# A change to a kernel

A Trainium2 kernel in raw Bass. Each change is traced through the code before it is run; then its result is given, and at the end why.

## The kernel

This version passes the check below. Parts that the changes do not touch are left out, as marked.

~~~python
from contextlib import ExitStack
import concourse.bass as bass
from concourse import mybir
ALU = mybir.AluOpType
ACT = mybir.ActivationFunctionType
AX = mybir.AxisListType
F32 = mybir.dt.float32
F32R = mybir.dt.float32r
BF16 = mybir.dt.bfloat16
P = 128
EPS_CONV_LN = 1e-6
EPS_TOKEN_LN = 1e-5
EPS_BN = 1e-5
MASKED = -3.0e38
FRONT = {
    3: [("residual", 0)], 4: [("center", 0), ("residual", 1)], 5: [("center", 1)],
    6: [("var", 0)], 7: [("var", 1)], 8: [("conv1", 0)], 9: [("conv1", 1)],
    10: [("norm", 0)], 11: [("norm", 1)], 12: [("conv2", 0)], 13: [("conv2", 1)],
    15: [("center2", 0)], 16: [("center2", 1)], 17: [("var2", 0)], 18: [("var2", 1)],
    20: [("norm2", 0)], 21: [("norm2", 1)], 22: [("gate", 0)],
    23: [("split", 0), ("back", 0)], 24: [("split", 1)], 25: [("route", 0)],
    26: [("split", 2), ("route", 1)], 28: [("route", 2)], 29: [("route", 3)],
}
TURN = 3
TAIL = {1: [("split", 3), ("dispatch", 0)], 2: [("back", 1)]}
STAGE_STEPS = ("center", "var", "conv1", "norm", "conv2", "center2", "var2", "norm2", "gate", "split", "route")
def metaformer_kernel(nc, x, w1, gamma1, beta1, mean1, var1, w2, gamma2, beta2, mean2, var2,
                      gate_w, gate_b, ffn_w1, ffn_w2, ffn_w3, out):
    B, C, H, W = x.shape
    E, D, HID = ffn_w1.shape
    _, _, KH, KW = w1.shape
    HW = H * W
    PAIRS = B // 2
    CW = 512
    CH = HW // CW
    ROWS = CW // W
    TPC = CW // P
    TILES = CH * TPC
    GROUPS = 2 * CH
    EP = E // 2
    SLOTS = GROUPS * EP
    UNITS = 2 * SLOTS
    ADDS = GROUPS * (EP - 1)
    TAPS = [(i, j) for i in range(KH) for j in range(KW)]
# ... lines 45 to 47 left out
    with ExitStack() as ctx:
        def sb(name, shape, dt):
            return ctx.enter_context(nc.sbuf_tensor(name, shape, dt))
        def bank(name, dt=F32, cols=CW):
            return ctx.enter_context(nc.psum_tensor(name, [P, cols], dt))
        def sem(name):
            return ctx.enter_context(nc.semaphore(name))
# ... lines 55 to 69 left out
        up_raw = sb("up_raw", [P, 2, E, HID], F32)
        up_hi = sb("up_hi", [P, 2, E, HID], F32R)
        up_lo = sb("up_lo", [P, 2, E, HID], F32R)
        down_w = sb("down_w", [P, E, D], F32)
        warm = sb("warm", [P, 2], F32)
        start = sb("start", [P, 11], F32)
        x_in = sb("x_in", [P, HW], F32)
        xc = sb("xc", [P, HW], F32)
        sq = sb("sq", [P, HW], F32)
        var_eps = sb("var_eps", [P, 2, CH, TPC, 2], F32)
        rstd_wide = sb("rstd_wide", [P, CH, 2 * TPC, C], F32)
        ones = sb("ones", [P, 2], F32)
        minus_half = sb("minus_half", [P, 2 * TPC], F32)
        rstd = sb("rstd", [P, 2, CH, TPC, 2], F32)
# ... lines 84 to 96 left out
        top = sb("top", [P, 8, 2 * TILES], F32)
        disp = sb("disp", [P, TILES, 2, E], F32)
        act_s = [sb(f"act_s{i}", [P, CW], F32) for i in range(2)]
        hidden = [sb(f"hidden{i}", [P, CW], F32) for i in range(4)]
        weighted = [sb(f"weighted{i}", [P, TPC, 2, D], F32) for i in range(2)]
        acc = [sb(f"acc{i}", [P, TPC, 2, D], F32) for i in range(2)]
        ffn = sb("ffn", [P, TILES, 2, D], F32)
        out_sb = [sb(f"out_sb{i}", [P, CW], F32) for i in range(CH)]
        up1 = [bank(f"up1_{i}") for i in range(2)]
        up2 = [bank(f"up2_{i}") for i in range(2)]
        down = [bank(f"down_{i}") for i in range(2)]
# ... lines 108 to 110 left out
        up_in = sem("up_in")
        x_loaded = sem("x_loaded")
        stored = [sem(f"stored{c}") for c in range(CH)]
        pool_made = sem("pool_made")
        dve_made = sem("dve_made")
        taps_signed = sem("taps_signed")
        taps_turned = sem("taps_turned")
        hi_made = sem("hi_made")
        weights_made = sem("weights_made")
        center_ready, center_read = sem("center_ready"), sem("center_read")
        var_ready, var_read = sem("var_ready"), sem("var_read")
        conv1_ready, conv1_read = sem("conv1_ready"), sem("conv1_read")
        conv2_ready, conv2_read = sem("conv2_ready"), sem("conv2_read")
# ... lines 124 to 129 left out
        rstd_ready, rstd2_ready = sem("rstd_ready"), sem("rstd2_ready")
        powed = sem("powed")
# ... lines 132 to 141 left out
        route_link = sem("route_link")
        up1_ready = sem("up1_ready")
        up2_ready = sem("up2_ready")
        silu_done = sem("silu_done")
        hidden_done = sem("hidden_done")
        down_done = sem("down_done")
        weighted_done = sem("weighted_done")
        added = sem("added")
        ffn_done = sem("ffn_done")
        block = ctx.enter_context(nc.Block())
        def turned(eng, front, slot, finish):
            front()
            for k in range(TURN):
                slot(k, 0, 0, False)
            if PAIRS > 1:
                with eng.Fori(0, PAIRS - 1) as p:
                    for k in range(TURN, SLOTS):
                        slot(k, p, p + 1, True)
                    for k in range(TURN):
                        slot(k, p + 1, p + 1, True)
            for k in range(TURN, SLOTS):
                slot(k, PAIRS - 1, 0, False)
            finish()
        def steps_of(k, looped):
            if k < TURN:
                return TAIL.get(k, []) if looped else []
            return [s for s in FRONT.get(k, []) if looped or s[0] in ("residual", "back")]
        def cols(c):
            return slice(c * CW, (c + 1) * CW)
        @block.sync
        def _(sp):
            sp.dma_start(x_in[:, :], x_pairs[0]).then_inc(x_loaded, 16)
            sp.dma_start(conv_raw[0:C, :], w1.rearrange("o c i j -> o (c i j)")).then_inc(conv_in, 16)
            sp.dma_start(conv_raw[C:P, :], w2.rearrange("o c i j -> o (c i j)")).then_inc(conv_in, 16)
            for m, w in enumerate((ffn_w1, ffn_w2)):
                for half in range(2):
                    sp.dma_start(up_raw[half * D:(half + 1) * D, m, :, :],
                                 w.rearrange("e d h -> d e h")).then_inc(up_in, 16)
            sp.dma_start(down_w[:, :, :], ffn_w3.rearrange("e h d -> h e d")).then_inc(up_in, 16)
            def store(c, p):
                sp.wait_ge(back_read[c], p + 2)
                sp.dma_start(out_pairs[p, :, cols(c)], out_sb[c][:, :]).then_inc(stored[c], 16)
            def load(q):
                sp.wait_ge(x2_ready, CH * q)
                sp.dma_start(x_in[:, :], x_pairs[q]).then_inc(x_loaded, 16)
            load(1)
            with sp.Fori(0, PAIRS - 2) as p:
                load(p + 2)
                for c in range(CH):
                    store(c, p)
            for p in range(PAIRS - 2, PAIRS):
                for c in range(CH):
                    store(c, p)
            for c in range(CH):
                sp.wait_ge(stored[c], 16 * PAIRS + 16)
        @block.gpsimd
        def _(pool):
# ... lines 199 to 211 left out
            for half in range(2):
                pool.wait_ge(pool_made, 8 + 2 * half)
                pool.dma_start(gate_mat[half * D:(half + 1) * D, half, :], gate_w).then_inc(consts_in, 16)
                pool.memset(mean_mat[half * C:(half + 1) * C, half * C:(half + 1) * C], 1.0 / C)\
                    .then_inc(pool_made, 1)
                pool.memset(mean_col[half * C:(half + 1) * C, half:half + 1], 1.0 / C).then_inc(pool_made, 1)
            pool.dma_start(gate_bias[:, :], gate_b.partition_broadcast(P)).then_inc(consts_in, 16)
            pool.wait_ge(pool_made, 12)
            pool.affine_select(out=ident[:, :], in_=ident[:, :], compare_op=ALU.not_equal, fill=1.0,
                               base=0, pattern=[[-1, P]], channel_multiplier=1).then_inc(pool_made, 1)
            pool.wait_ge(consts_in, 16 * 19)
            pool.wait_ge(dve_made, 7)
            pool.tensor_tensor(bn_tmp[:, :, 0:1], bn_tmp[:, :, 0:1],
                               minus_half[:, 0:2].unsqueeze(2), ALU.pow).then_inc(pool_made, 1)
            def step(name, c, p, q):
                if name in ("var", "var2"):
                    n = 0 if name == "var" else 1
                    pool.wait_ge((var_read, var2_read)[n], CH * q + c + 1)
                    pool.tensor_tensor(rstd[:, n, c, :, :], var_eps[:, n, c, :, :],
                                       minus_half[:, :].rearrange("p (t a) -> p t a", a=2), ALU.pow).then_inc(powed, 1)
                    pool.wait_ge(powed, 2 * CH * q + CH * n + c + 1)
                    pool.tensor_tensor(rstd_wide[:, c, :, :],
                                       rstd[:, n, c, :, :].rearrange("p t a -> p (t a)").unsqueeze(2)
                                       .to_broadcast([P, 2 * TPC, C]),
                                       ones[:, 0:1].unsqueeze(2).to_broadcast([P, 2 * TPC, C]), ALU.mult)\
                        .then_inc((rstd_ready, rstd2_ready)[n], 1)
                elif name == "conv2":
                    pool.wait_ge(x2_kept, CH * q)
                    pool.wait_ge(relu_ready, CH * q + c + 1)
                    pool.tensor_tensor(x2[:, cols(c)], x_in[:, cols(c)], bn_sum[:, cols(c)], ALU.add)\
                        .then_inc(x2_ready, 1)
            def front():
                for name in STAGE_STEPS:
                    for c in range(CH):
                        step(name, c, 0, 0)
            def slot(k, p, q, looped):
                group, ep = k // EP, k % EP
                if ep > 0:
                    n = (EP - 1) * group + ep - 1
                    pool.wait_ge(weighted_done, SLOTS * p + k + 3)
                    if ep > 1:
                        pool.wait_ge(added, ADDS * p + n + 2)
                    pool.tensor_tensor(acc[group % 2][:, :, :, :], acc[group % 2][:, :, :, :],
                                       weighted[n % 2][:, :, :, :], ALU.add).then_inc(added, 1)
                if ep == EP - 1:
                    chunk, image = group // 2, group % 2
                    pool.wait_ge(back_ready[chunk], p + 1)
                    pool.wait_ge(added, ADDS * p + (EP - 1) * (group + 1) + 2)
                    pool.tensor_tensor(ffn[:, chunk * TPC:(chunk + 1) * TPC, image, :],
                                       acc[group % 2][:, :, 0, :], acc[group % 2][:, :, 1, :], ALU.add)\
                        .then_inc(ffn_done, 1)
                for name, c in steps_of(k, looped):
                    step(name, c, p - 1 if (name, c) == ("back", 1) else p, q)
            turned(pool, front, slot, lambda: None)
        @block.scalar
        def _(act):
            act.wait_ge(dve_made, 1)
            act.activation(warm[:, 1:2], warm[:, 0:1], ACT.Silu).then_inc(silu_done, 2)
            act.wait_ge(dve_made, 11)
            act.wait_ge(conv_in, 32)
            for half in range(2):
                act.activation(conv_sign[:, :, half, :],
                               conv_raw[:, :].rearrange("p (c t) -> p t c", t=len(TAPS)), ACT.Sign)\
                    .then_inc(taps_signed, 1)
            def make_hi():
                act.wait_ge(up_in, 16 * 5)
                for m in range(2):
                    act.activation(up_hi[:, m, :, :], up_raw[:, m, :, :], ACT.Copy).then_inc(hi_made, 1)
            def step(name, c, p, q):
                if name == "residual":
                    act.wait_ge(back_read[c], p + 1)
                    act.wait_ge(x2_ready, CH * (p + 1))
                    act.activation(x2_keep[:, cols(c)], x2[:, cols(c)], ACT.Copy).then_inc(x2_kept, 1)
                elif name == "center":
                    act.wait_ge(center_ready, CH * q + c + 1)
                    act.wait_ge(xn_ready, CH * q)
                    act.activation(sq[:, cols(c)], misc[c][:, :], ACT.Square)
                    act.activation(sign1[:, c * ROWS:(c + 1) * ROWS, 1:W + 1],
                                   misc[c][:, :].rearrange("p (h w) -> p h w", w=W), ACT.Sign)
                    act.activation(xc[:, cols(c)], misc[c][:, :], ACT.Copy).then_inc(center_read, 1)
                elif name == "conv2":
                    act.wait_ge(conv2_read, CH * q + c + 1)
                    act.activation(bn_sum[:, cols(c)], bn_sum[:, cols(c)], ACT.Relu, bias=bn[:, 1, 1:2])\
                        .then_inc(relu_ready, 1)
                elif name == "center2":
                    act.wait_ge(center2_ready, CH * q + c + 1)
                    act.activation(sq[:, cols(c)], misc[c][:, :], ACT.Square)
                    act.activation(xc[:, cols(c)], misc[c][:, :], ACT.Copy).then_inc(center2_read, 1)
                elif name == "split":
                    chunk, image = c // 2, c % 2
                    rows = slice(image * D, (image + 1) * D)
                    act.wait_ge(xn_ready, CH * (q + 1))
                    if not isinstance(q, int) or q > 0:
                        act.wait_ge(up2_ready, UNITS * q - UNITS + 2 * EP * (c + 1))
                    act.activation(xs[rows, c, :], xn[rows, cols(chunk)], ACT.Copy).then_inc(xs_hi_ready, 1)
                elif name == "route" and c == 1:
                    act.wait_ge(gap_ready, q + 1)
                    act.activation(top[:, 5, :], top[:, 4, :], ACT.Tanh, scale=0.5).then_inc(tanh_ready, 1)
            def front():
                for name in STAGE_STEPS:
                    for c in range(4 if name in ("split", "route") else CH):
                        step(name, c, 0, 0)
                    if name == "conv1":
                        make_hi()
            def slot(k, p, q, looped):
                for u in (2 * k, 2 * k + 1):
                    act.wait_ge(up1_ready, UNITS * p + u + 1)
                    act.wait_ge(hidden_done, UNITS * p + u + 1)
                    act.activation(act_s[u % 2][:, :], up1[u % 2][:, :], ACT.Silu).then_inc(silu_done, 1)
                for name, c in steps_of(k, looped):
                    step(name, c, p - 1 if (name, c) == ("back", 1) else p, q)
            turned(act, front, slot, lambda: None)
        @block.tensor
        def _(pe):
            pe.wait_ge(pool_made, 13)
            pe.wait_ge(dve_made, 6)
            def transpose_taps():
                pe.wait_ge(taps_signed, 2)
                turned_taps = misc[1][:, :].bitcast(BF16)
                for t in range(len(TAPS)):
                    last = pe.transpose(turned_taps[:, t * P:(t + 1) * P],
                                        conv_sign[:, t, :, :].rearrange("p a c -> p (a c)"), ident_b[:, :])
                last.then_inc(taps_turned, 1)
            def conv(c, which, image):
                for t, (i, j) in enumerate(TAPS):
                    last = pe.matmul(misc[c][:, :], conv_w[:, which, t, :],
                                     image[:, c * ROWS + i:(c + 1) * ROWS + i, j:j + W],
                                     start=(t == 0), stop=(t == len(TAPS) - 1))
                return last
            def step(name, c, p, q):
                if name == "center":
                    pe.wait_ge(x_loaded, 16 * (q + 1))
                    pe.wait_ge(gate_read, q)
                    if not isinstance(q, int):
                        pe.wait_ge(back_read[c], p + 1)
                    pe.matmul(misc[c][:, :], center_mat[:, :], x_in[:, cols(c)], start=True, stop=True)\
                        .then_inc(center_ready, 1)
                elif name in ("var", "var2"):
                    n = 0 if name == "var" else 1
                    pe.wait_ge((center_read, center2_read)[n], CH * q + c + 1)
                    for t in range(TPC):
                        last = pe.matmul(misc[c][:, 2 * t:2 * t + 2],
                                         sq[:, c * CW + t * P:c * CW + (t + 1) * P], mean_col[:, :],
                                         start=True, stop=True)
                    last.then_inc((var_ready, var2_ready)[n], 1)
                elif name in ("norm", "norm2"):
                    n = 0 if name == "norm" else 1
                    pe.wait_ge((conv1_read, var2_read)[n], CH * q + c + 1)
                    pe.wait_ge((rstd_ready, rstd2_ready)[n], CH * q + c + 1)
                    for t in range(TPC):
                        last = pe.transpose(misc[c][:, t * P:(t + 1) * P],
                                            rstd_wide[:, c, 2 * t:2 * t + 2, :].rearrange("p a c -> p (a c)"),
                                            ident[:, :])
                    last.then_inc((norm_ready, norm2_ready)[n], 1)
                elif name == "conv1":
                    pe.wait_ge(var_read, CH * q + c + 1)
                    pe.wait_ge(center_read, CH * (q + 1))
                    conv(c, 0, sign1).then_inc(conv1_ready, 1)
                elif name == "conv2":
                    pe.wait_ge(conv1_read, CH * (q + 1))
                    pe.wait_ge(x_ln_ready, CH * q + c + 1)
                    conv(c, 1, sign2).then_inc(conv2_ready, 1)
                elif name == "center2":
                    pe.wait_ge(conv2_read, CH * q + c + 1)
                    pe.wait_ge(x2_ready, CH * q + c + 1)
                    pe.matmul(misc[c][:, :], center_mat[:, :], x2[:, cols(c)], start=True, stop=True)\
                        .then_inc(center2_ready, 1)
                elif name == "gate" and c == 0:
                    pe.wait_ge(xn_ready, CH * (q + 1))
                    for j in range(TILES):
                        last = pe.matmul(misc[0][:, j * 2 * E:(j + 1) * 2 * E], xn[:, j * P:(j + 1) * P],
                                         gate_mat[:, :, :].rearrange("p a e -> p (a e)"), start=True, stop=True)
                    last.then_inc(gate_ready, 1)
                elif name == "back":
                    pe.wait_ge(ffn_done, GROUPS * p + 2 * (c + 1) + 2)
                    if c == 0:
                        pe.wait_ge(gate_read, q + 1 if not isinstance(q, int) else PAIRS)
                    else:
                        pe.wait_ge(xn_ready, CH * (q + 1) if not isinstance(q, int) else CH * PAIRS)
                    for t in range(TPC):
                        last = pe.transpose(misc[c][:, t * P:(t + 1) * P],
                                            ffn[:, c * TPC + t, :, :].rearrange("p a d -> p (a d)"), ident[:, :])
                    last.then_inc(back_ready[c], 1)
            def front():
                for name in STAGE_STEPS:
                    for c in range(CH):
                        step(name, c, 0, 0)
                    if name == "center":
                        pe.wait_ge(center_read, CH)
                        transpose_taps()
                        pe.wait_ge(weights_made, 1)
            def down_product(u, p):
                k, e = u // 2, u % E
                pe.wait_ge(hidden_done, UNITS * p + u + 3)
                if u % 2 == 0:
                    pe.wait_ge(weighted_done, SLOTS * p + k + 1)
                for t in range(TPC):
                    last = pe.matmul(down[k % 2][:, (2 * t + u % 2) * D:(2 * t + u % 2 + 1) * D],
                                     hidden[u % 4][:, t * P:(t + 1) * P], down_w[:, e, :],
                                     start=True, stop=True)
                last.then_inc(down_done, 1)
            def slot(k, p, q, looped):
                group = k // EP
                if k == 0 and isinstance(p, int):
                    pe.wait_ge(weights_made, 3)
                if k % EP == 0:
                    pe.wait_ge(xs_ready, GROUPS * p + group + 1)
                for u in (2 * k, 2 * k + 1):
                    e = u % E
                    for m, (banks, free, ready) in enumerate(((up1, silu_done, up1_ready),
                                                              (up2, hidden_done, up2_ready))):
                        pe.wait_ge(free, UNITS * p + u + 1)
                        pe.matmul(banks[u % 2][:, :], up_hi[:, m, e, :], xs[:, group, :], start=True, stop=False)
                        pe.matmul(banks[u % 2][:, :], up_lo[:, m, e, :], xs[:, group, :], start=False, stop=True)\
                            .then_inc(ready, 1)
                    if u >= 2:
                        down_product(u - 2, p)
                    elif not isinstance(p, int):
                        down_product(u - 2 + UNITS, p - 1)
                for name, c in steps_of(k, looped):
                    step(name, c, p - 1 if (name, c) == ("back", 1) else p, q)
            def finish():
                for u in (UNITS - 2, UNITS - 1):
                    down_product(u, PAIRS - 1)
                step("back", 1, PAIRS - 1, 0)
            turned(pe, front, slot, finish)
        @block.vector
        def _(dve):
            dve.memset(warm[:, :], 0.0).then_inc(dve_made, 1)
            dve.memset(sign1[:, :, :], 0.0).then_inc(dve_made, 1)
            dve.memset(sign2[:, :, :], 0.0).then_inc(dve_made, 1)
            for i, (free, count) in enumerate(((hidden_done, 2), (down_done, 4), (added, 2),
                                               (weighted_done, 2), (ffn_done, 2),
                                               (back_ready[0], 1), (back_ready[1], 1), (back_read[0], 1),
                                               (back_read[1], 1), (stored[0], 16), (stored[1], 16))):
                dve.memset(start[:, i:i + 1], 0.0).then_inc(free, count)
            dve.wait_ge(pool_made, 13)
            dve.tensor_copy(ident_b[:, :], ident[:, :]).then_inc(dve_made, 1)
            dve.tensor_tensor(center_mat[:, :], ident[:, :], mean_mat[:, :], ALU.subtract).then_inc(dve_made, 1)
            dve.tensor_copy(first_rank[:, :], rank_int[:, :]).then_inc(dve_made, 1)
            dve.wait_ge(consts_in, 16 * 19)
            raw = bn_raw[:, :].rearrange("p (k v) -> p k v", k=2)
            dve.tensor_scalar(bn_tmp[:, :, 0:1], raw[:, :, 3:4], EPS_BN, None, ALU.add).then_inc(dve_made, 1)
            dve.wait_ge(pool_made, 14)
            dve.tensor_tensor(bn[:, :, 0:1], bn_tmp[:, :, 0:1], raw[:, :, 0:1], ALU.mult).then_inc(dve_made, 1)
# ... lines 457 to 462 left out
            def place_taps():
                dve.wait_ge(taps_turned, 1)
                turned_taps = misc[1][:, :].bitcast(BF16)[:, 0:len(TAPS) * P]
                turned_taps = turned_taps.rearrange("p (t k o) -> p t k o", t=len(TAPS), k=2)
                for half in range(2):
                    rows = slice(half * C, (half + 1) * C)
                    for k in range(2):
                        last = dve.tensor_copy(conv_w[rows, k, :, rows], turned_taps[rows, :, k, :])
                last.then_inc(weights_made, 1)
            def make_lo():
                for m in range(2):
                    dve.wait_ge(hi_made, m + 1)
                    dve.tensor_tensor(up_lo[:, m, :, :], up_raw[:, m, :, :], up_hi[:, m, :, :].bitcast(F32),
                                      ALU.subtract).then_inc(weights_made, 1)
            LINKS = 15
            def spread(a):
                return a.unsqueeze(2).to_broadcast([P, 2 * TILES, E])
            def ranks():
                return first_rank[:, :].unsqueeze(1).to_broadcast([P, 2 * TILES, E])
            def pick_first(values, best, pick, q, at):
                dve.tensor_reduce(best, values, AX.X, ALU.max).then_inc(route_link, 1)
                dve.wait_ge(route_link, LINKS * q + at)
                dve.tensor_tensor(match[:, :, :], values, spread(best), ALU.is_equal).then_inc(route_link, 1)
                dve.wait_ge(route_link, LINKS * q + at + 1)
                dve.tensor_tensor(key[:, :, :], match[:, :, :], ranks(), ALU.mult).then_inc(route_link, 1)
                dve.wait_ge(route_link, LINKS * q + at + 2)
                dve.tensor_reduce(top[:, 7, :], key[:, :, :], AX.X, ALU.max).then_inc(route_link, 1)
                dve.wait_ge(route_link, LINKS * q + at + 3)
                dve.tensor_tensor(pick[:, :, :], key[:, :, :], spread(top[:, 7, :]), ALU.is_equal).then_inc(route_link, 1)
            def step(name, c, p, q):
# ... lines 493 to 534 left out
                elif name == "route" and c == 1:
                    dve.wait_ge(route_link, LINKS * q + 5)
                    dve.scalar_tensor_tensor(out=logits[:, :, :], in0=pick1[:, :, :], scalar=MASKED,
                                             in1=logits[:, :, :], op0=ALU.mult, op1=ALU.add)\
                        .then_inc(route_link, 1)
                    dve.wait_ge(route_link, LINKS * q + 6)
                    pick_first(logits[:, :, :], top[:, 1, :], pick2, q, 7)
                    dve.tensor_tensor(top[:, 4, :], top[:, 0, :], top[:, 1, :], ALU.subtract).then_inc(gap_ready, 1)
                elif name == "route" and c == 2:
                    dve.wait_ge(tanh_ready, q + 1)
                    dve.tensor_scalar(top[:, 2, :], top[:, 5, :], 0.5, 0.5, ALU.mult, ALU.add).then_inc(route_link, 1)
                    dve.tensor_scalar(top[:, 3, :], top[:, 5, :], -0.5, 0.5, ALU.mult, ALU.add)\
                        .then_inc(route_link, 1)
                elif name == "route" and c == 3:
                    dve.wait_ge(route_link, LINKS * q + 13)
                    dve.tensor_tensor(pick1[:, :, :], pick1[:, :, :], spread(top[:, 2, :]), ALU.mult)\
                        .then_inc(route_link, 1)
                    dve.tensor_tensor(pick2[:, :, :], pick2[:, :, :], spread(top[:, 3, :]), ALU.mult)\
                        .then_inc(route_link, 1)
                elif name == "dispatch":
                    dve.wait_ge(route_link, LINKS * q + LINKS)
                    dve.wait_ge(weighted_done, SLOTS * q + 2)
                    dve.tensor_tensor(disp[:, :, :, :].rearrange("p t a e -> p (t a) e"), pick1[:, :, :],
                                      pick2[:, :, :], ALU.add).then_inc(disp_done, 1)
# ... lines 559 to 564 left out
            def front():
                for name in STAGE_STEPS:
                    for c in range(4 if name in ("split", "route") else CH):
                        step(name, c, 0, 0)
                    if name == "center":
                        place_taps()
                    if name == "conv1":
                        make_lo()
                step("dispatch", 0, 0, 0)
            def weigh(k, p):
                group, ep = k // EP, k % EP
                chunk, image = group // 2, group % 2
                dve.wait_ge(down_done, UNITS * p + 2 * k + 6)
                weights = disp[:, chunk * TPC:(chunk + 1) * TPC, image, 2 * ep:2 * ep + 2]
                weights = weights.unsqueeze(3).to_broadcast([P, TPC, 2, D])
                if k == 0:
                    dve.wait_ge(disp_done, p + 1)
                if ep == 0:
                    dve.wait_ge(ffn_done, GROUPS * p + group + 1)
                    dst = acc[group % 2]
                else:
                    n = (EP - 1) * group + ep - 1
                    dve.wait_ge(added, ADDS * p + n + 1)
                    dst = weighted[n % 2]
                dve.tensor_tensor(dst[:, :, :, :], down[k % 2][:, :].rearrange("p (t a d) -> p t a d", a=2, d=D),
                                  weights, ALU.mult).then_inc(weighted_done, 1)
            def slot(k, p, q, looped):
                for u in (2 * k, 2 * k + 1):
                    dve.wait_ge(silu_done, UNITS * p + u + 3)
                    dve.wait_ge(up2_ready, UNITS * p + u + 1)
                    dve.wait_ge(down_done, UNITS * p + u + 1)
                    dve.tensor_tensor(hidden[u % 4][:, :], act_s[u % 2][:, :], up2[u % 2][:, :], ALU.mult)\
                        .then_inc(hidden_done, 1)
                for name, c in steps_of(k, looped):
                    if name == "split" and c == 3 or name == "dispatch":
                        continue
                    step(name, c, p - 1 if (name, c) == ("back", 1) else p, q)
                if k == 0 and not isinstance(p, int):
                    weigh(SLOTS - 1, p - 1)
                elif k > 0:
                    if k == 1 and looped:
                        step("split", 3, p, q)
                        step("dispatch", 0, p, q)
                    weigh(k - 1, p)
            def finish():
                weigh(SLOTS - 1, PAIRS - 1)
                step("back", 1, PAIRS - 1, 0)
            turned(dve, front, slot, finish)
_INS = ["x", "L0_conv_w1", "L0_conv_gamma1", "L0_conv_beta1", "L0_conv_mean1", "L0_conv_var1",
        "L0_conv_w2", "L0_conv_gamma2", "L0_conv_beta2", "L0_conv_mean2", "L0_conv_var2",
        "L0_ffn_gate_w", "L0_ffn_gate_b", "L0_ffn_w1", "L0_ffn_w2", "L0_ffn_w3"]
def kernel(**inputs):
# ... lines 617 to 622 left out
    for name in _INS:
        a = _np.ascontiguousarray(inputs[name])
        arrays[f"in_{name}"] = a
        args.append(nc.dram_tensor(f"in_{name}", a.shape, _mybir.dt.from_np(a.dtype), kind="ExternalInput").ap())
    shape = arrays["in_x"].shape
    args.append(nc.dram_tensor("out_0", shape, _mybir.dt.float32, kind="ExternalOutput").ap())
# ... lines 629 to 632 left out
~~~

## The check

Each version is built for the chip and then run in the instruction-level simulator with its race detector on. The run must end, and the outputs must be finite and agree with the reference within bounds. A version can fail by a data race, a semaphore race, a deadlock, NaN or inf, wrong values, a read of memory that it has not written, or a refusal by the build. The simulator fills memory that was never written with NaN and refuses most reads of bytes that still belong to an earlier tile.

## Change 1, to the kernel above

~~~diff
--- before.py
+++ after.py
@@ -7,22 +7,31 @@
 F32 = mybir.dt.float32
 F32R = mybir.dt.float32r
 BF16 = mybir.dt.bfloat16
+F16 = mybir.dt.float16
+U32 = mybir.dt.uint32
 P = 128
 EPS_CONV_LN = 1e-6
 EPS_TOKEN_LN = 1e-5
 EPS_BN = 1e-5
 MASKED = -3.0e38
+LEAST_WEIGHT = 2.0 ** -30
+EXPONENT_BITS = 0x7F800000
 FRONT = {
-    3: [("residual", 0)], 4: [("center", 0), ("residual", 1)], 5: [("center", 1)],
-    6: [("var", 0)], 7: [("var", 1)], 8: [("conv1", 0)], 9: [("conv1", 1)],
-    10: [("norm", 0)], 11: [("norm", 1)], 12: [("conv2", 0)], 13: [("conv2", 1)],
-    15: [("center2", 0)], 16: [("center2", 1)], 17: [("var2", 0)], 18: [("var2", 1)],
-    20: [("norm2", 0)], 21: [("norm2", 1)], 22: [("gate", 0)],
-    23: [("split", 0), ("back", 0)], 24: [("split", 1)], 25: [("route", 0)],
-    26: [("split", 2), ("route", 1)], 28: [("route", 2)], 29: [("route", 3)],
+    5: [("residual", 0), ("center", 0)], 6: [("residual", 1), ("center", 1)],
+    7: [("var", 0)], 8: [("var", 1)], 9: [("conv1", 0)], 10: [("conv1", 1)],
+    11: [("norm", 0)], 12: [("norm", 1)], 13: [("conv2", 0)], 14: [("conv2", 1)],
+    16: [("center2", 0)], 17: [("center2", 1)], 18: [("var2", 0)], 19: [("var2", 1)],
+    21: [("norm2", 0)], 22: [("norm2", 1)], 23: [("gate", 0)],
+    24: [("split", 0), ("back", 0)], 25: [("split", 1)], 26: [("route", 0)],
+    27: [("split", 2), ("route", 1)], 29: [("route", 2)], 30: [("route", 3)],
 }
-TURN = 3
-TAIL = {1: [("split", 3), ("dispatch", 0)], 2: [("back", 1)]}
+TURN = 5
+TAIL = {1: [("split", 3)], 4: [("back", 1)]}
+HI_LAG = 1
+LO_LAG = 2
+DOWN_LAG = 4
+WEIGH_LAG = 3
+RING = 8
 STAGE_STEPS = ("center", "var", "conv1", "norm", "conv2", "center2", "var2", "norm2", "gate", "split", "route")
 def metaformer_kernel(nc, x, w1, gamma1, beta1, mean1, var1, w2, gamma2, beta2, mean2, var2,
                       gate_w, gate_b, ffn_w1, ffn_w2, ffn_w3, out):
@@ -70,9 +79,15 @@
         up_raw = sb("up_raw", [P, 2, E, HID], F32)
         up_hi = sb("up_hi", [P, 2, E, HID], F32R)
         up_lo = sb("up_lo", [P, 2, E, HID], F32R)
-        down_w = sb("down_w", [P, E, D], F32)
+        down_raw = sb("down_raw", [P, E, D], F32)
+        down_hi = sb("down_hi", [P, E, D], F16)
+        down_lo = sb("down_lo", [P, E, D], F16)
+        largest = sb("largest", [P, 3], F32)
+        largest_all = sb("largest_all", [P, 3], F32)
+        scales = sb("scales", [P, 2], F32)
+        unscale = sb("unscale", [P, 3], F32)
         warm = sb("warm", [P, 2], F32)
-        start = sb("start", [P, 11], F32)
+        start = sb("start", [P, 13], F32)
         x_in = sb("x_in", [P, HW], F32)
         xc = sb("xc", [P, HW], F32)
         sq = sb("sq", [P, HW], F32)
@@ -98,6 +113,8 @@
         disp = sb("disp", [P, TILES, 2, E], F32)
         act_s = [sb(f"act_s{i}", [P, CW], F32) for i in range(2)]
         hidden = [sb(f"hidden{i}", [P, CW], F32) for i in range(4)]
+        hidden_hi = [sb(f"hidden_hi{i}", [P, CW], F16) for i in range(RING)]
+        hidden_lo = [sb(f"hidden_lo{i}", [P, CW], F16) for i in range(RING)]
         weighted = [sb(f"weighted{i}", [P, TPC, 2, D], F32) for i in range(2)]
         acc = [sb(f"acc{i}", [P, TPC, 2, D], F32) for i in range(2)]
         ffn = sb("ffn", [P, TILES, 2, D], F32)
@@ -117,6 +134,8 @@
         taps_turned = sem("taps_turned")
         hi_made = sem("hi_made")
         weights_made = sem("weights_made")
+        WM_LARGEST, WM_W2, WM_UP, WM_ALL = 4, 13, 15, 18
+        reduced = sem("reduced")
         center_ready, center_read = sem("center_ready"), sem("center_read")
         var_ready, var_read = sem("var_ready"), sem("var_read")
         conv1_ready, conv1_read = sem("conv1_ready"), sem("conv1_read")
@@ -144,6 +163,8 @@
         up2_ready = sem("up2_ready")
         silu_done = sem("silu_done")
         hidden_done = sem("hidden_done")
+        hi_done = sem("hi_done")
+        lo_done = [sem(f"lo_done{i}") for i in range(2)]
         down_done = sem("down_done")
         weighted_done = sem("weighted_done")
         added = sem("added")
@@ -166,6 +187,10 @@
             if k < TURN:
                 return TAIL.get(k, []) if looped else []
             return [s for s in FRONT.get(k, []) if looped or s[0] in ("residual", "back")]
+        def before(n, lag, total, p):
+            if n >= lag:
+                return n - lag, p
+            return None if isinstance(p, int) else (n - lag + total, p - 1)
         def cols(c):
             return slice(c * CW, (c + 1) * CW)
         @block.sync
@@ -177,7 +202,7 @@
                 for half in range(2):
                     sp.dma_start(up_raw[half * D:(half + 1) * D, m, :, :],
                                  w.rearrange("e d h -> d e h")).then_inc(up_in, 16)
-            sp.dma_start(down_w[:, :, :], ffn_w3.rearrange("e h d -> h e d")).then_inc(up_in, 16)
+            sp.dma_start(down_raw[:, :, :], ffn_w3.rearrange("e h d -> h e d")).then_inc(up_in, 16)
             def store(c, p):
                 sp.wait_ge(back_read[c], p + 2)
                 sp.dma_start(out_pairs[p, :, cols(c)], out_sb[c][:, :]).then_inc(stored[c], 16)
@@ -220,6 +245,7 @@
             pool.affine_select(out=ident[:, :], in_=ident[:, :], compare_op=ALU.not_equal, fill=1.0,
                                base=0, pattern=[[-1, P]], channel_multiplier=1).then_inc(pool_made, 1)
             pool.wait_ge(consts_in, 16 * 19)
+            pool.wait_ge(pool_made, 13)
             pool.wait_ge(dve_made, 7)
             pool.tensor_tensor(bn_tmp[:, :, 0:1], bn_tmp[:, :, 0:1],
                                minus_half[:, 0:2].unsqueeze(2), ALU.pow).then_inc(pool_made, 1)
@@ -229,12 +255,6 @@
                     pool.wait_ge((var_read, var2_read)[n], CH * q + c + 1)
                     pool.tensor_tensor(rstd[:, n, c, :, :], var_eps[:, n, c, :, :],
                                        minus_half[:, :].rearrange("p (t a) -> p t a", a=2), ALU.pow).then_inc(powed, 1)
-                    pool.wait_ge(powed, 2 * CH * q + CH * n + c + 1)
-                    pool.tensor_tensor(rstd_wide[:, c, :, :],
-                                       rstd[:, n, c, :, :].rearrange("p t a -> p (t a)").unsqueeze(2)
-                                       .to_broadcast([P, 2 * TPC, C]),
-                                       ones[:, 0:1].unsqueeze(2).to_broadcast([P, 2 * TPC, C]), ALU.mult)\
-                        .then_inc((rstd_ready, rstd2_ready)[n], 1)
                 elif name == "conv2":
                     pool.wait_ge(x2_kept, CH * q)
                     pool.wait_ge(relu_ready, CH * q + c + 1)
@@ -244,7 +264,15 @@
                 for name in STAGE_STEPS:
                     for c in range(CH):
                         step(name, c, 0, 0)
-            def slot(k, p, q, looped):
+                    if name == "var":
+                        pool.wait_ge(weights_made, WM_LARGEST)
+                        pool.partition_all_reduce(largest_all[:, :], largest[:, :], P, bass.bass_isa.ReduceOp.max)\
+                            .then_inc(reduced, 1)
+            def low_part(u, p):
+                pool.wait_ge(hi_done, UNITS * p + u + 1)
+                pool.tensor_tensor(hidden_lo[u % RING][:, :], hidden[u % 4][:, :], hidden_hi[u % RING][:, :],
+                                   ALU.subtract).then_inc(lo_done[0], 1)
+            def add_up(k, p):
                 group, ep = k // EP, k % EP
                 if ep > 0:
                     n = (EP - 1) * group + ep - 1
@@ -260,9 +288,18 @@
                     pool.tensor_tensor(ffn[:, chunk * TPC:(chunk + 1) * TPC, image, :],
                                        acc[group % 2][:, :, 0, :], acc[group % 2][:, :, 1, :], ALU.add)\
                         .then_inc(ffn_done, 1)
+            def slot(k, p, q, looped):
+                if at := before(2 * k, LO_LAG, UNITS, p):
+                    low_part(*at)
+                if at := before(k, WEIGH_LAG, SLOTS, p):
+                    add_up(*at)
                 for name, c in steps_of(k, looped):
                     step(name, c, p - 1 if (name, c) == ("back", 1) else p, q)
-            turned(pool, front, slot, lambda: None)
+            def finish():
+                low_part(UNITS - 2, PAIRS - 1)
+                for k in range(SLOTS - WEIGH_LAG, SLOTS):
+                    add_up(k, PAIRS - 1)
+            turned(pool, front, slot, finish)
         @block.scalar
         def _(act):
             act.wait_ge(dve_made, 1)
@@ -274,14 +311,22 @@
                                conv_raw[:, :].rearrange("p (c t) -> p t c", t=len(TAPS)), ACT.Sign)\
                     .then_inc(taps_signed, 1)
             def make_hi():
-                act.wait_ge(up_in, 16 * 5)
+                act.wait_ge(weights_made, WM_W2)
                 for m in range(2):
                     act.activation(up_hi[:, m, :, :], up_raw[:, m, :, :], ACT.Copy).then_inc(hi_made, 1)
+                act.activation(down_hi[:, :, :], down_raw[:, :, :], ACT.Copy).then_inc(hi_made, 1)
             def step(name, c, p, q):
                 if name == "residual":
                     act.wait_ge(back_read[c], p + 1)
                     act.wait_ge(x2_ready, CH * (p + 1))
                     act.activation(x2_keep[:, cols(c)], x2[:, cols(c)], ACT.Copy).then_inc(x2_kept, 1)
+                elif name in ("var", "var2"):
+                    n = 0 if name == "var" else 1
+                    act.wait_ge(powed, 2 * CH * q + CH * n + c + 1)
+                    act.activation(rstd_wide[:, c, :, :],
+                                   rstd[:, n, c, :, :].rearrange("p t a -> p (t a)").unsqueeze(2)
+                                   .to_broadcast([P, 2 * TPC, C]), ACT.Copy)\
+                        .then_inc((rstd_ready, rstd2_ready)[n], 1)
                 elif name == "center":
                     act.wait_ge(center_ready, CH * q + c + 1)
                     act.wait_ge(xn_ready, CH * q)
@@ -313,14 +358,20 @@
                         step(name, c, 0, 0)
                     if name == "conv1":
                         make_hi()
+            def high_part(u, p):
+                act.wait_ge(hidden_done, UNITS * p + u + 3)
+                act.wait_ge(down_done, UNITS * p + u + 1)
+                act.activation(hidden_hi[u % RING][:, :], hidden[u % 4][:, :], ACT.Copy).then_inc(hi_done, 1)
             def slot(k, p, q, looped):
                 for u in (2 * k, 2 * k + 1):
                     act.wait_ge(up1_ready, UNITS * p + u + 1)
                     act.wait_ge(hidden_done, UNITS * p + u + 1)
                     act.activation(act_s[u % 2][:, :], up1[u % 2][:, :], ACT.Silu).then_inc(silu_done, 1)
+                    if at := before(u, HI_LAG, UNITS, p):
+                        high_part(*at)
                 for name, c in steps_of(k, looped):
                     step(name, c, p - 1 if (name, c) == ("back", 1) else p, q)
-            turned(act, front, slot, lambda: None)
+            turned(act, front, slot, lambda: high_part(UNITS - 1, PAIRS - 1))
         @block.tensor
         def _(pe):
             pe.wait_ge(pool_made, 13)
@@ -402,18 +453,20 @@
                         pe.wait_ge(weights_made, 1)
             def down_product(u, p):
                 k, e = u // 2, u % E
-                pe.wait_ge(hidden_done, UNITS * p + u + 3)
+                pe.wait_ge(lo_done[u % 2], UNITS // 2 * p + u // 2 + 3)
                 if u % 2 == 0:
                     pe.wait_ge(weighted_done, SLOTS * p + k + 1)
+                parts = ((hidden_hi, down_hi), (hidden_hi, down_lo), (hidden_lo, down_hi))
                 for t in range(TPC):
-                    last = pe.matmul(down[k % 2][:, (2 * t + u % 2) * D:(2 * t + u % 2 + 1) * D],
-                                     hidden[u % 4][:, t * P:(t + 1) * P], down_w[:, e, :],
-                                     start=True, stop=True)
+                    for n, (h, w) in enumerate(parts):
+                        last = pe.matmul(down[k % 2][:, (2 * t + u % 2) * D:(2 * t + u % 2 + 1) * D],
+                                         h[u % RING][:, t * P:(t + 1) * P], w[:, e, :],
+                                         start=(n == 0), stop=(n == len(parts) - 1))
                 last.then_inc(down_done, 1)
             def slot(k, p, q, looped):
                 group = k // EP
                 if k == 0 and isinstance(p, int):
-                    pe.wait_ge(weights_made, 3)
+                    pe.wait_ge(weights_made, WM_ALL)
                 if k % EP == 0:
                     pe.wait_ge(xs_ready, GROUPS * p + group + 1)
                 for u in (2 * k, 2 * k + 1):
@@ -424,14 +477,12 @@
                         pe.matmul(banks[u % 2][:, :], up_hi[:, m, e, :], xs[:, group, :], start=True, stop=False)
                         pe.matmul(banks[u % 2][:, :], up_lo[:, m, e, :], xs[:, group, :], start=False, stop=True)\
                             .then_inc(ready, 1)
-                    if u >= 2:
-                        down_product(u - 2, p)
-                    elif not isinstance(p, int):
-                        down_product(u - 2 + UNITS, p - 1)
+                    if at := before(u, DOWN_LAG, UNITS, p):
+                        down_product(*at)
                 for name, c in steps_of(k, looped):
                     step(name, c, p - 1 if (name, c) == ("back", 1) else p, q)
             def finish():
-                for u in (UNITS - 2, UNITS - 1):
+                for u in range(UNITS - DOWN_LAG, UNITS):
                     down_product(u, PAIRS - 1)
                 step("back", 1, PAIRS - 1, 0)
             turned(pe, front, slot, finish)
@@ -440,7 +491,8 @@
             dve.memset(warm[:, :], 0.0).then_inc(dve_made, 1)
             dve.memset(sign1[:, :, :], 0.0).then_inc(dve_made, 1)
             dve.memset(sign2[:, :, :], 0.0).then_inc(dve_made, 1)
-            for i, (free, count) in enumerate(((hidden_done, 2), (down_done, 4), (added, 2),
+            for i, (free, count) in enumerate(((hidden_done, 2), (down_done, RING), (added, 2),
+                                               (lo_done[0], 2), (lo_done[1], 2),
                                                (weighted_done, 2), (ffn_done, 2),
                                                (back_ready[0], 1), (back_ready[1], 1), (back_read[0], 1),
                                                (back_read[1], 1), (stored[0], 16), (stored[1], 16))):
@@ -469,11 +521,44 @@
                     for k in range(2):
                         last = dve.tensor_copy(conv_w[rows, k, :, rows], turned_taps[rows, :, k, :])
                 last.then_inc(weights_made, 1)
+            def find_scales():
+                dve.wait_ge(up_in, 16 * 5)
+                for m in range(2):
+                    dve.tensor_reduce(largest[:, m:m + 1], up_raw[:, m, :, :].rearrange("p e h -> p (e h)"),
+                                      AX.X, ALU.max, apply_absolute_value=True).then_inc(weights_made, 1)
+                dve.tensor_reduce(largest[:, 2:3], down_raw[:, :, :].rearrange("p e d -> p (e d)"),
+                                  AX.X, ALU.max, apply_absolute_value=True).then_inc(weights_made, 1)
+                dve.wait_ge(reduced, 1)
+            def scale_weights():
+                def then(ins, count):
+                    ins.then_inc(weights_made, 1)
+                    dve.wait_ge(weights_made, count)
+                then(dve.tensor_scalar(largest[:, :], largest_all[:, :], LEAST_WEIGHT, None, ALU.max), 5)
+                then(dve.tensor_tensor(largest[:, 1:2], largest[:, 0:1], largest[:, 1:2], ALU.mult), 6)
+                then(dve.reciprocal(scales[:, :], largest[:, 1:3]), 7)
+                then(dve.tensor_scalar(scales[:, 0:1], scales[:, 0:1], 2.0 ** 15 / D ** 2, None, ALU.mult), 8)
+                then(dve.tensor_scalar(scales[:, 1:2], scales[:, 1:2], 2.0 ** 14, None, ALU.mult), 9)
+                then(dve.tensor_scalar(scales[:, :].bitcast(U32), scales[:, :].bitcast(U32), EXPONENT_BITS, None,
+                                       ALU.bitwise_and), 10)
+                then(dve.tensor_tensor(unscale[:, 0:1], scales[:, 0:1], scales[:, 1:2], ALU.mult), 11)
+                dve.tensor_scalar(down_raw[:, :, :], down_raw[:, :, :], scales[:, 1:2], None, ALU.mult)\
+                    .then_inc(weights_made, 1)
+                dve.tensor_scalar(up_raw[:, 1, :, :], up_raw[:, 1, :, :], scales[:, 0:1], None, ALU.mult)\
+                    .then_inc(weights_made, 1)
             def make_lo():
                 for m in range(2):
                     dve.wait_ge(hi_made, m + 1)
                     dve.tensor_tensor(up_lo[:, m, :, :], up_raw[:, m, :, :], up_hi[:, m, :, :].bitcast(F32),
                                       ALU.subtract).then_inc(weights_made, 1)
+                dve.wait_ge(hi_made, 3)
+                dve.tensor_tensor(down_lo[:, :, :], down_raw[:, :, :], down_hi[:, :, :], ALU.subtract)\
+                    .then_inc(weights_made, 1)
+                dve.reciprocal(unscale[:, 1:2], unscale[:, 0:1]).then_inc(weights_made, 1)
+                dve.wait_ge(weights_made, WM_ALL - 1)
+                dve.tensor_scalar(unscale[:, 2:3], unscale[:, 1:2], -0.5, None, ALU.mult).then_inc(weights_made, 1)
+                dve.wait_ge(weights_made, WM_ALL)
+                dve.tensor_scalar(unscale[:, 1:2], unscale[:, 1:2], 0.5, None, ALU.mult).then_inc(weights_made, 1)
+                dve.wait_ge(weights_made, WM_ALL + 1)
             LINKS = 15
             def spread(a):
                 return a.unsqueeze(2).to_broadcast([P, 2 * TILES, E])
@@ -542,8 +627,10 @@
                     dve.tensor_tensor(top[:, 4, :], top[:, 0, :], top[:, 1, :], ALU.subtract).then_inc(gap_ready, 1)
                 elif name == "route" and c == 2:
                     dve.wait_ge(tanh_ready, q + 1)
-                    dve.tensor_scalar(top[:, 2, :], top[:, 5, :], 0.5, 0.5, ALU.mult, ALU.add).then_inc(route_link, 1)
-                    dve.tensor_scalar(top[:, 3, :], top[:, 5, :], -0.5, 0.5, ALU.mult, ALU.add)\
+                    dve.tensor_scalar(top[:, 2, :], top[:, 5, :], unscale[:, 1:2], unscale[:, 1:2],
+                                      ALU.mult, ALU.add).then_inc(route_link, 1)
+                    dve.tensor_scalar(top[:, 3, :], top[:, 5, :], unscale[:, 2:3], unscale[:, 1:2],
+                                      ALU.mult, ALU.add)\
                         .then_inc(route_link, 1)
                 elif name == "route" and c == 3:
                     dve.wait_ge(route_link, LINKS * q + 13)
@@ -568,13 +655,17 @@
                         step(name, c, 0, 0)
                     if name == "center":
                         place_taps()
+                    if name == "var":
+                        find_scales()
                     if name == "conv1":
+                        scale_weights()
+                    if name == "norm":
                         make_lo()
                 step("dispatch", 0, 0, 0)
             def weigh(k, p):
                 group, ep = k // EP, k % EP
                 chunk, image = group // 2, group % 2
-                dve.wait_ge(down_done, UNITS * p + 2 * k + 6)
+                dve.wait_ge(down_done, UNITS * p + 2 * k + 2 + RING)
                 weights = disp[:, chunk * TPC:(chunk + 1) * TPC, image, 2 * ep:2 * ep + 2]
                 weights = weights.unsqueeze(3).to_broadcast([P, TPC, 2, D])
                 if k == 0:
@@ -588,26 +679,30 @@
                     dst = weighted[n % 2]
                 dve.tensor_tensor(dst[:, :, :, :], down[k % 2][:, :].rearrange("p (t a d) -> p t a d", a=2, d=D),
                                   weights, ALU.mult).then_inc(weighted_done, 1)
+            def low_part(u, p):
+                dve.wait_ge(hi_done, UNITS * p + u + 1)
+                dve.tensor_tensor(hidden_lo[u % RING][:, :], hidden[u % 4][:, :], hidden_hi[u % RING][:, :],
+                                  ALU.subtract).then_inc(lo_done[1], 1)
             def slot(k, p, q, looped):
                 for u in (2 * k, 2 * k + 1):
                     dve.wait_ge(silu_done, UNITS * p + u + 3)
                     dve.wait_ge(up2_ready, UNITS * p + u + 1)
-                    dve.wait_ge(down_done, UNITS * p + u + 1)
+                    dve.wait_ge(lo_done[u % 2], UNITS // 2 * p + u // 2 + 1)
                     dve.tensor_tensor(hidden[u % 4][:, :], act_s[u % 2][:, :], up2[u % 2][:, :], ALU.mult)\
                         .then_inc(hidden_done, 1)
+                    if u % 2 == 1:
+                        if at := before(u, LO_LAG, UNITS, p):
+                            low_part(*at)
+                if k == WEIGH_LAG and looped:
+                    step("dispatch", 0, p, p)
+                if at := before(k, WEIGH_LAG, SLOTS, p):
+                    weigh(*at)
                 for name, c in steps_of(k, looped):
-                    if name == "split" and c == 3 or name == "dispatch":
-                        continue
                     step(name, c, p - 1 if (name, c) == ("back", 1) else p, q)
-                if k == 0 and not isinstance(p, int):
-                    weigh(SLOTS - 1, p - 1)
-                elif k > 0:
-                    if k == 1 and looped:
-                        step("split", 3, p, q)
-                        step("dispatch", 0, p, q)
-                    weigh(k - 1, p)
             def finish():
-                weigh(SLOTS - 1, PAIRS - 1)
+                low_part(UNITS - 1, PAIRS - 1)
+                for k in range(SLOTS - WEIGH_LAG, SLOTS):
+                    weigh(k, PAIRS - 1)
                 step("back", 1, PAIRS - 1, 0)
             turned(dve, front, slot, finish)
 _INS = ["x", "L0_conv_w1", "L0_conv_gamma1", "L0_conv_beta1", "L0_conv_mean1", "L0_conv_var1",
~~~

### Trace

1. The hunks in order.
- Constants: `F16`, `U32`, the weight bounds, `FRONT` moved by one slot (its residuals by two), `TURN = 5`, `TAIL`, four lags, `RING = 8`.
- Buffers: `down_w` becomes `down_raw`, `down_hi`, `down_lo`; new `largest`, `largest_all`, `scales`, `unscale`; `start` has 13 columns; 8 `hidden_hi` and 8 `hidden_lo`.
- Semaphores: `reduced`, `hi_done`, `lo_done[0..1]`, named values of `weights_made`; helper `before`.
- SP: the down load goes to `down_raw`.
- Pool: a wait on `pool_made`; the wide copy leaves; partition reduce, `low_part` and lagged `add_up` come.
- ACT: the wide copy, `down_hi` and `high_part` come.
- PE: three fp16 products per quarter, lag 4, wait on `WM_ALL`.
- DVE: scales, low parts, pointer scalars in route 2, odd `low_part`, `weigh` with lag 3, dispatch at slot 3.

2. Does `weights_made` match its constants? `place_taps` gives 1 and the three reduces of `find_scales` give 4 = `WM_LARGEST`. `scale_weights` has seven `then` calls, 5 to 11, then the two scalings give 12 and 13 = `WM_W2`. `make_lo` gives 14, 15, 16 for the low weights, 17 for the reciprocal, 18 and 19 for the two halvings. `dve.wait_ge(weights_made, WM_ALL - 1)` is 17, met by the reciprocal. All increments are from DVE. Counts agree.

3. Are the short DVE chains ordered? The Trainium skill's VectorE page says a same-engine read after write needs a semaphore. `then` waits after each of its seven writes, so `scales` is settled at 10 before it scales `down_raw`, and `unscale[:, 0:1]` at 11. Column 2 reads column 1 after 17, and column 1 is halved after 18, so the negative half is taken from the full reciprocal. The final wait on 19 stands before route 2. `largest` is overwritten only after `reduced`, which follows Pool's read. Closed.

4. Can the front lock? Pool finishes both `var` steps, waits for 4, then reduces; DVE finishes its `var` steps, reduces, then waits for `reduced`. ACT's `var` waits on `powed`, which Pool issues before its wait for 4. `make_hi` waits for 13 after ACT's conv1 position; DVE reaches 13 after conv1, which needs only PE. DVE's `norm` needs `rstd_ready`, given by ACT before `make_hi`. DVE's `make_lo` then waits for `hi_made` 3. No cycle. The DVE `step` body is partly left out.

5. Is `rstd_wide` safe on ACT? The read of `rstd` waits on `powed >= 2*CH*q + CH*n + c + 1`, and Pool posts var 0, var 1, var2 0, var2 1 in that order. The next writes to either buffer come after a later `center` or `center2` chain: PE's transposes precede its `center2` or next `center`, ACT reads that bank, and PE's next `var` waits on ACT's mark before Pool can run. Both old readers are ordered.

6. The sizes: slots up to 30 in `FRONT` and the two-entry lists suit CH = 2, GROUPS = 4, EP = 8, SLOTS = 32, UNITS = 64 (the drawn shapes are not printed).
`lo_done[i]` starts at 2, `down_done` at 8. For u = 0, `high_part` needs `hidden_done` 3 and `down_done` 1, the latter met by the start. For u = 8 it needs `down_done` 9, so product 0 has finished reading `hidden_hi[0]` and `hidden_lo[0]`. In pair p, u = 0 needs 64p+1, which is the product of unit 56 of the previous pair. Eight buffers are right.

7. Is `hidden[u % 4]` overwritten early, now that DVE no longer waits on `down_done`? Unit 4 needs `lo_done[0] >= 3`, so low part 0 is done; unit 5 needs `lo_done[1] >= 3`, low part 1. Each low part waits for `hi_done >= u+1`, so ACT's read is finished as well. PE no longer reads `hidden`. The wait `lo_done[u % 2] >= 32p + u//2 + 3` closes PE's reads of both halves. Even units come from Pool only and odd ones from DVE only after the DVE start, and Pool's first follows `hidden_done` 3, so no wait can be met by the wrong increment.

8. Do the lags make a cycle? Take slot 7. PE issues products 10 and 11: low 10 comes from Pool slot 6, low 11 from DVE slot 6. Product 10 also needs `weighted_done` for weigh 3, in DVE slot 6. DVE's weigh 4 needs products 8 and 9, from PE slot 6. ACT's high 14 needs hidden 14, whose wait is low 10. Pool's low 12 needs high 12, from ACT slot 6. DVE's low 13 needs high 13, which ACT issues at unit 14. ACT's var at the slot's end waits on Pool's pow, which waits on DVE var, all behind work already satisfied. Nothing points forward.

9. The turns. In the prologue p is the integer 0, so `before(0, ...)` gives None; in the loop k = 0 reaches back to units 60 to 63 of p−1. Epilogue slots start at 5, above every slot lag, and unit 10 is above 4. `finish` supplies low 62 on Pool, high 63 on ACT, low 63 on DVE, products 60 to 63, and weigh and add 29 to 31. Each unit appears once.

10. Dispatch at slot 3 precedes weigh 0 in the same slot; weigh 31 of the old pair ran in slot 2, which meets `SLOTS * q + 2`. In the prologue it runs in `front`. Back 1 moves to slot 4; add 31 is in Pool slot 2. Residual 1 and center 1 come at slot 6, after back 1. Pool's conv2 still waits on `x2_kept`. Split 3 in slot 1 comes before group 3 is needed at slot 24. Closed.

11. PSUM: three consecutive matmuls with `start` only for n = 0 write one column block. The PSUM page says `first_mm` clears bits, not data, over the bank; earlier blocks are complete when the next starts, so their sums stay. Weigh waits for both units.

12. Values: normalised rows give a sum of |x| of at most D, so |silu·up2| is at most D²·m0·m1, and the scale keeps it near 2^15, below fp16's limit; down weights stay under 2^14. Masking to the exponent gives powers of two, so scaling is exact, and raw-bit mode passes the immediate as a 32-bit pattern. hi·hi + hi·lo + lo·hi drops only lo·lo. Route 2 gives (1 ± tanh)·0.5 divided by both scales, linear through `disp`.

13. Operands: two fp32 pointer scalars share a dtype; Pool's new operations touch SBUF only; `partition_all_reduce` is cross-partition work for Pool. Its argument form, and `apply_absolute_value`, cannot be confirmed from the Trainium skill. Growth is about 16 KiB for the ring and a few for weights, with visible buffers well under the limit. `start` has 13 entries for 13 columns.

14. No fault found. The riskiest access is the reuse of `hidden_hi`/`hidden_lo`, closed by `act.wait_ge(down_done, UNITS * p + u + 1)` with the start at RING. The remaining doubt lies in builder arguments and unseen step lines. The forecast is a pass.

Verdict before the run: it passes the check (chance of passing: 84 in 100).

### Result

The version passed the check.

## Why change 1 passed

A near version failed with a data race:

~~~text
PsumBankConflict: PSUM bank conflict (core 0): DVE READ(down_1) and the earlier PE WRITE(down_1) both use PSUM bank 5, partitions 0-31, and nothing orders them: the earlier instruction is PE instruction #8754 and engine DVE is only synchronized with PE instructions through #8742.
Prior Instruction I-4655 :  PE Matmult out=[dt.float32@down_1_set+448:[[512, 128], [1, 64]]] in=[dt.float16@down_hi_set+704:[[1024, 128], [1, 64]], dt.float16@hidden_lo3_set+384:[[512, 128], [1, 128]]] start_tensor_calc=False stop_tensor_calc=True tile_size=(128, 128) tile_position=(0, 0)  update:S[down_done]++1
[cut]
~~~

From that version to this one:

~~~diff
--- before.py
+++ after.py
@@ -666,5 +666,5 @@
                 group, ep = k // EP, k % EP
                 chunk, image = group // 2, group % 2
-                dve.wait_ge(down_done, UNITS * p + 2 * k + 6)
+                dve.wait_ge(down_done, UNITS * p + 2 * k + 2 + RING)
                 weights = disp[:, chunk * TPC:(chunk + 1) * TPC, image, 2 * ep:2 * ep + 2]
                 weights = weights.unsqueeze(3).to_broadcast([P, TPC, 2, D])
~~~

The easy break is the count in `weigh`. `down_done` now starts at `RING` = 8, so after products 0 to 2k+1 of pair p it holds 64p + 2k + 10. The new wait, `UNITS * p + 2 * k + 2 + RING`, asks for exactly that. The earlier kernel started at 4, where `+ 6` was equally exact.

The near version kept `+ 6` with the start at 8, four products short. Inside a turn DVE is still protected: in slot k it has waited for `up2_ready` of unit 2k+1, and PE issued product 2k−5, the last one `weigh(k - 3)` needs, before that matmul.

`finish` has no such wait. The printed write is at +448, `hidden_lo3`, `down_hi` +704: u % 8 = 3 and u % 16 = 11. The likely pair is `weigh(29)` and product 59. The short wait covers products only through 55, and the last up matmul, of unit 63, comes just before product 59. That product has 4 × 3 = 12 matmuls, matching #8742 to #8754.

The rule is the PSUM page's: two engines on one bank and quadrant must be kept apart. The message applies it to bank 5.

On a chip. No chip run of this version is shown, and a pass in the simulator leaves that open.

The trace in hindsight. The trace tested the buffer ring in step 6 and the slot lags in step 8, and both recount correctly. The deciding place was only touched: step 8 says weigh 4 needs products 8 and 9, and step 11 ends with "Weigh waits for both units", without setting `2 * k + 2 + RING` against the start of 8. Step 9 lists the `finish` work without asking what orders DVE there. Step 4's "DVE's `norm` needs `rstd_ready`" rested on left-out lines, since the printed wait is PE's. Step 13's doubt over the arguments of `partition_all_reduce` and `apply_absolute_value` is settled for the build and the simulator only.

To carry over. When a change raises a semaphore's starting credit, recount every wait on it against the new start, including the drain after the loop, where waits that covered a short count inside the loop no longer occur.
